# A change to a kernel

A Trainium2 kernel in raw Bass. Each change is traced through the code before it is run; then its result is given, and at the end why.

## The inputs

From the reference program:

~~~python
kernel_name = 'mk_macaron_d4_jaxref_r8_67c879'
~~~

The reference program's inputs, by name, type and shape:

~~~text
L0_attn_x: float32 [4, 512, 128]
L0_attn_Wc_down: float32 [128, 64]
L0_attn_Wq_up: float32 [64, 128]
L0_attn_Wkv_up: float32 [64, 16]
L0_attn_Wc_proj: float32 [128, 128]
L0_ffn_Wg: float32 [128, 8]
L0_ffn_bg: float32 [8]
L0_ffn_We: float32 [8, 128, 128]
L0_ffn_be: float32 [8, 128]
L1_attn_Wq: float32 [128, 128]
L1_attn_bq: float32 [128]
L1_attn_Wk: float32 [128, 128]
L1_attn_bk: float32 [128]
L1_attn_Wv: float32 [128, 128]
L1_attn_bv: float32 [128]
L1_attn_Wo: float32 [128, 128]
L1_attn_bo: float32 [128]
L1_ffn_W_r: float32 [128, 128]
L1_ffn_W_k: float32 [128, 128]
L1_ffn_W_v: float32 [128, 128]
L1_ffn_mu_r: float32 [128]
L1_ffn_mu_k: float32 [128]
L2_attn_Wq: float32 [128, 128]
L2_attn_bq: float32 [128]
L2_attn_Wk: float32 [128, 128]
L2_attn_bk: float32 [128]
L2_attn_Wv: float32 [128, 128]
L2_attn_bv: float32 [128]
L2_attn_Wf: float32 [16, 128]
L2_attn_bf: float32 [16]
L2_attn_Wo: float32 [128, 128]
L2_attn_bo: float32 [128]
L2_ffn_w_gate: int32 [384, 128]
L2_ffn_w_up: int32 [384, 128]
L2_ffn_w_down: int32 [128, 384]
L3_attn_time_decay: float32 [128]
L3_attn_time_first: float32 [128]
L3_attn_time_mix_k: float32 [128]
L3_attn_time_mix_v: float32 [128]
L3_attn_time_mix_r: float32 [128]
L3_attn_Wk: float32 [128, 128]
L3_attn_Wv: float32 [128, 128]
L3_attn_Wr: float32 [128, 128]
L3_attn_Wo: float32 [128, 128]
L3_ffn_Wqkv: float32 [6, 128, 3072]
L3_ffn_q_scale: float32 [6, 64]
L3_ffn_k_scale: float32 [6, 64]
L3_ffn_Wo: float32 [6, 1024, 128]
L3_ffn_ln_g: float32 [6, 128]
L3_ffn_ln_b: float32 [6, 128]
L3_ffn_W1: float32 [6, 128, 682]
L3_ffn_b1: float32 [6, 682]
L3_ffn_W2: float32 [6, 341, 128]
L3_ffn_b2: float32 [6, 128]
~~~

## The kernel

This version passes the check below. Parts that the changes do not touch are left out, as marked.

~~~python
from collections import namedtuple
from contextlib import ExitStack
import concourse.bass as bass
from concourse import mybir
F32 = mybir.dt.float32
BF16 = mybir.dt.bfloat16
I32 = mybir.dt.int32
ALU = mybir.AluOpType
ACT = mybir.ActivationFunctionType
AX = mybir.AxisListType
P = 128
NB, T = 4, 512
TILES = T // P
# ... lines 14 to 18 left out
DEPTH, LHEADS, LD, WIN = 6, 16, 64, 32
PAIRS = LHEADS // 2
# ... lines 21 to 31 left out
def program(nc, d, out, sublayers):
    with ExitStack() as ctx:
        def sb(name, shape, dt=F32):
            return ctx.enter_context(nc.sbuf_tensor(name, shape, dt))
        psum = ctx.enter_context(nc.psum_tensor("psum", [P, 8 * 512], F32))
# ... lines 37 to 447 left out
        uses = [(i, part) for i in range(ATTENDED + 1) for part in (0, 1, "turn", 2, 3)
                if (turn_of(i) is not None if part == "turn" else i < ATTENDED)]
# ... lines 450 to 590 left out
        def dense_mix_pe(pe, causal, group, part, N):
# ... lines 592 to 595 left out
            lo, hi = (middle, T) if part else (q0, middle)
            if lo == hi:
                return
            if part == 0:
# ... lines 600 to 785 left out
        def dense_dve(dve, u, q, causal, N):
            dense_prepare_dve(dve, q, causal, N)
            dve.wait_ge(da.max_zeroed, N.max_zeroed + 1)
            for i, part in uses:
                if part == "turn":
                    dense_lay_max_dve(dve, i, N)
                else:
                    dense_max_dve(dve, causal, i, part, N)
# ... lines 794 to 994 left out
            for b in range(NB):
                quad_scale_dve(dve, q, b, now(b))
                dve.wait_ge(qn.qn_normed, NB * q + b + 1)
                if b >= 1:
                    dve.wait_ge(tm.tm_mixed, 3 * b)
                nc.vector.tensor_tensor(tm_d, now(b), prev(b), ALU.subtract).then_inc(tm.tm_diff, 1)
                dve.wait_ge(tm.tm_diff, b + 1)
                for i, mu in enumerate((w.tm_mk, w.tm_mv, w.tm_mr)):
                    nc.vector.scalar_tensor_tensor(tm_in[:, b, i, :], tm_d, mu[:, 0:1], prev(b), ALU.mult, ALU.add).then_inc(tm.tm_mixed, 1)
            for b in range(NB):
                dve.wait_ge(tm.tm_ek_kept, b + 1)
                dve.wait_ge(tm.tm_v_ready, b + 1)
                nc.vector.tensor_tensor(tm_ekv[:, b, :], tm_bank("v", b), tm_ek[:, b, :], ALU.mult).then_inc(tm.tm_ekv_ready, 1)
            dve.wait_ge(tm.tm_edge, 1)
            step, steps = link(dve, tm.tm_step, 0)
            for b in range(NB):
                dve.wait_ge(tm.tm_ekv_ready, b + 1)
                if b >= 1:
                    dve.wait_ge(tm.tm_num_ready, b)
                for i, src in enumerate((tm_ekv, tm_ek)):
                    nc.vector.tensor_tensor_scan(state[:, i, 1:1 + T], ew[:, 0:1].broadcast_to([P, T]), src[:, b, :], 0.0, ALU.mult,
                                                 ALU.add).then_inc(tm.tm_scanned, 1)
                dve.wait_ge(tm.tm_scanned, 2 * b + 2)
                step(nc.vector.scalar_tensor_tensor(tm_den, tm_ek[:, b, :], eu[:, 0:1], state[:, 1, 0:T], ALU.mult, ALU.add))
                nc.vector.scalar_tensor_tensor(tm_num, tm_ekv[:, b, :], eu[:, 0:1], state[:, 0, 0:T], ALU.mult, ALU.add).then_inc(tm.tm_num_ready, 1)
                step(nc.vector.reciprocal(tm_inv, tm_den))
                dve.wait_ge(tm.tm_num_ready, b + 1)
                step(nc.vector.tensor_tensor(tm_num, tm_num, tm_inv, ALU.mult))
                dve.wait_ge(tm.tm_sr_kept, b + 1)
                nc.vector.tensor_tensor(tm_y[:, b, :], tm_num, tm_sr[:, b, :], ALU.mult).then_inc(tm.tm_y_ready, 1)
                if b >= 1:
                    time_residual_dve(dve, b - 1)
                dve.wait_ge(tm.tm_y_ready, b + 1)
            time_residual_dve(dve, NB - 1)
            assert steps[0] == TM_STEPS
        de = sems("deep_loaded_even deep_loaded_odd deep_pads_zeroed deep_shifted deep_tabs_ready deep_qk_ready deep_qk_squared "
                  "deep_sq_summed deep_clamped deep_sq_inv deep_inv_ready deep_rope_parts deep_summed deep_roped deep_turned deep_turn_kept "
                  "deep_v_ready deep_v_kept deep_v_moved_0 deep_v_moved_1 deep_v_moved_2 deep_v_moved_3 deep_scores_ready deep_max deep_less_max deep_exped deep_row_sum deep_row_inv "
                  "deep_probs_ready deep_probs_turned deep_probs_kept deep_pv_done deep_o_kept deep_attn_ready "
                  "deep_attn_added deep_ffn_shifted deep_mean_ready deep_centred deep_squared deep_var_ready deep_var_kept "
                  "deep_rstd_ready deep_rstd_spread deep_normed deep_affine deep_gate_ready deep_a_ready deep_gelu_done "
                  "deep_hidden_ready deep_ffn_ready deep_unit_end")
        deep_loaded = (de.deep_loaded_even, de.deep_loaded_odd)
        deep_v_moved = (de.deep_v_moved_0, de.deep_v_moved_1, de.deep_v_moved_2, de.deep_v_moved_3)
        MOVES = 4
        N_DEEP = 16 * len(layered)
        UNITS = DEPTH * NB
        ALL = UNITS * TILES
        LAST = 4 * (UNITS - 1) + 11
        top[0] = 0
        tabs = new(4, TILES, LD)
        qT = [new(PAIRS, P) for _ in range(2)]
        kT = new(PAIRS, WIN + T)
        V = new(T // WIN, T)
        qk_sq = new(2 * LHEADS, LD)
        turned = new(2 * LHEADS, LD)
        roped = [new(2 * LHEADS, LD) for _ in range(2)]
        probs = [new(PAIRS, 2, 2 * WIN) for _ in range(2)]
        probsT = new(2, T)
        oT = new(PAIRS, T)
        hidden = new(3, T)
        xs = [new(WIN + T) for _ in range(2)]
        h_low, h_rcp = new(2 * LHEADS), new(2 * LHEADS)
        h_inv = [new(2 * LHEADS) for _ in range(2)]
        row_max, row_sum, row_inv = (new(LHEADS) for _ in range(3))
        var = new(TILES)
        xf = xn[:, 0:T]
        dn = xc[:, :]
        DEEP_PADS = 4
        R = [P, LHEADS, 2 * WIN]
        flat = [half.rearrange("p a r c -> p (a r) c") for half in probs]
        scores = psum[:, 0:1024].rearrange("p (r a c) -> p a r c", r=2, c=2 * WIN)
        qk_half = psum[:, 1024:2048].rearrange("p (h d) -> p h d", d=LD)
        turns = psum[:, 2048:3072]
        HALVES = (slice(0, LHEADS), slice(LHEADS, 2 * LHEADS))
        def z_of(m):
            b = m % NB
            return z[:, b * T:(b + 1) * T]
        def layer_of(m):
            return deep_w[(m // NB) % 2]
# ... lines 1075 to 1081 stand in the diff
                pe.wait_ge(de.deep_o_kept, i - 1)
            elif j == 1:
                pe.wait_ge(de.deep_less_max, i)
            for jj in range(WPT):
                for r in range(2):
                    r64, kind = slice(64 * r, 64 * r + 64), 1 if t or jj else 0
# ... lines 1088 to 1099 stand in the diff
                        last = nc.tensor.matmul(bank(r)[32 * jj:32 * jj + 32, pair * 64:pair * 64 + 64],
# ... lines 1101 to 1107 stand in the diff
            if j + 1 < ALL:
                pe.wait_ge(de.deep_turn_kept, 2 * (i + 2))
            else:
                pe.wait_ge(de.deep_v_kept, i + 1)
            for m in range(PAIRS):
                last = nc.tensor.matmul(turns[:, m * P:(m + 1) * P], probs[j % 2][:, m, :, :], w.ident[:, :], start=True, stop=True,
                                        is_transpose=True)
            last.then_inc(de.deep_probs_turned, 1)
        def qk_pe(pe, c, a, half):
            i, unit_, t = c * ALL + a, a // TILES, a % TILES
            if half == 0:
                if t == 0:
                    pe.wait_ge(de.deep_shifted, 2 * (c * UNITS + unit_) + 2)
                    if unit_ % NB == 0:
                        loaded(pe, c, unit_)
                if a >= 1:
                    pe.wait_ge(de.deep_rope_parts, 4 * i)
            else:
                pe.wait_ge(de.deep_rope_parts, 4 * i + 2)
            wqkv = layer_of(unit_).wqkv
            for cc in range(2):
                last = nc.tensor.matmul(bank(2 + cc), xs[unit_ % 2][:, WIN + t * P:WIN + (t + 1) * P],
                                        wqkv[:, half * INNER + cc * 512:half * INNER + (cc + 1) * 512], start=True, stop=True)
            last.then_inc(de.deep_qk_ready, 1)
        def turn_pe(pe, c, a, half):
            i = c * ALL + a
            pe.wait_ge(de.deep_roped, 2 * i + half + 1)
            if half == 1:
                pe.wait_ge(de.deep_turn_kept, 2 * i + 1)
            elif a >= 1:
                pe.wait_ge(de.deep_v_kept, i)
            for m in range(PAIRS):
                h = LHEADS * half + 2 * m
                last = nc.tensor.matmul(turns[:, m * P:(m + 1) * P], roped[a % 2][:, h:h + 2, :], w.ident[:, :], start=True, stop=True,
                                        is_transpose=True)
            last.then_inc(de.deep_turned, 1)
        def value_pe(pe, c, a):
            i, unit_, t = c * ALL + a, a // TILES, a % TILES
            if a >= 1:
                pe.wait_ge(de.deep_probs_kept, i)
            vw = layer_of(unit_).wqkv[:, 2 * INNER:3 * INNER].rearrange("c (p r d) -> c r p d", r=2, d=LD)
            for q in range(2):
                wi = WPT * t + 2 * q + 1
                for r in range(2):
                    last = nc.tensor.matmul(turns[64 * r:64 * r + 64, q * 512:(q + 1) * 512],
                                            xs[unit_ % 2][:, WIN * wi:WIN * wi + 2 * WIN], vw[:, r, :, :], start=True, stop=True)
            last.then_inc(de.deep_v_ready, 1)
        def mix_open_pe(pe, c, j):
            i, t = c * ALL + j, j % TILES
            pe.wait_ge(de.deep_probs_kept, i + 1)
            pe.wait_ge(de.deep_v_kept, i + 1)
            pe.wait_ge(deep_v_moved[t], 16 * MOVES * (c * UNITS + j // TILES + 1))
            if j + 1 < ALL:
                pe.wait_ge(de.deep_less_max, i + 2)
            apart(pe)
            mix_pe(j, 0)
        def mix_close_pe(pe, c, j):
            mix_pe(j, 1).then_inc(de.deep_pv_done, 1)
        def mix_pe(j, part):
            t = j % TILES
            for pair in range(PAIRS // 2 * part, PAIRS // 2 * (part + 1), 2):
                for jj in range(WPT):
                    for odd in range(2):
                        for r in range(2):
                            side = r ^ odd
                            half, col = (pair + odd) // 4, (pair + odd) % 4 * P + jj * WIN
                            to = (pair // 2) * P + jj * WIN
                            last = nc.tensor.matmul(bank(odd)[64 * side:64 * side + 64, to:to + WIN],
                                                    V[64 * r:64 * r + 64, WPT * t + jj, (pair + odd) * 64:(pair + odd) * 64 + 64],
                                                    probsT[64 * r:64 * r + 64, half, col:col + WIN], start=True, stop=True)
            return last
        WO_FIRST = 3
        def wo_first_pe(pe, c, m):
            g_ = c * UNITS + m
            pe.wait_ge(de.deep_o_kept, TILES * (g_ + 1))
            if m >= 1:
                pe.wait_ge(de.deep_hidden_ready, 3 * (g_ - 1) + 2)
            wo = layer_of(m).wo
            for pair in range(WO_FIRST):
                nc.tensor.matmul(bank(6), wo[:, pair, :], oT[:, pair, :], start=(pair == 0), stop=False)
        def wo_rest_pe(pe, c, m):
            wo = layer_of(m).wo
            for pair in range(WO_FIRST, PAIRS):
                last = nc.tensor.matmul(bank(6), wo[:, pair, :], oT[:, pair, :], start=False, stop=(pair == PAIRS - 1))
            last.then_inc(de.deep_attn_ready, 1)
        def mean_pe(pe, c, m):
            g_ = c * UNITS + m
            if m >= 1:
                pe.wait_ge(de.deep_unit_end, g_)
            pe.wait_ge(de.deep_ffn_shifted, 2 * g_ + 2)
            nc.tensor.matmul(bank(7), w.avg[:, :], xf, start=True, stop=True).then_inc(de.deep_mean_ready, 1)
        def var_pe(pe, c, m):
            pe.wait_ge(de.deep_squared, c * UNITS + m + 1)
            for t in range(TILES):
                last = nc.tensor.matmul(bank(6)[:, t:t + 1], xc_sq[:, t * P:(t + 1) * P], w.avg[:, 0:1], start=True, stop=True)
            last.then_inc(de.deep_var_ready, 1)
        def spread_pe(pe, c, m):
            pe.wait_ge(de.deep_rstd_ready, c * UNITS + m + 1)
            for t in range(TILES):
                last = nc.tensor.matmul(bank(7)[:, t * P:(t + 1) * P], rstd[:, t:t + 1].broadcast_to([P, P]),
                                        w.ident[:, :], start=True, stop=True, is_transpose=True)
            last.then_inc(de.deep_rstd_spread, 1)
        def gate_pe(pe, c, m, j):
            g_ = c * UNITS + m
            if j < 2:
                pe.wait_ge(de.deep_affine, g_ + 1)
            else:
                pe.wait_ge(de.deep_gelu_done, 3 * g_ + 1)
            c0, rows = DIB[j]
            nc.tensor.matmul(bank(6 + j % 2)[0:rows, :], layer_of(m).w1[:, DI + c0:DI + c0 + rows], dn, start=True,
                             stop=True).then_inc(de.deep_gate_ready, 1)
        def a_pe(pe, c, m, j):
            g_ = c * UNITS + m
            if j < 2:
                pe.wait_ge(de.deep_gelu_done, 3 * g_ + 2 + j)
            else:
                pe.wait_ge(de.deep_hidden_ready, 3 * g_ + 1)
            c0, rows = DIB[j]
            nc.tensor.matmul(bank(7 - j % 2)[0:rows, :], layer_of(m).w1[:, c0:c0 + rows], dn, start=True,
                             stop=True).then_inc(de.deep_a_ready, 1)
        def down_pe(pe, c, m):
            pe.wait_ge(de.deep_hidden_ready, 3 * (c * UNITS + m) + 3)
            for j, (c0, rows) in enumerate(DIB):
                last = nc.tensor.matmul(bank(7), layer_of(m).w2[0:rows, j, :], hidden[0:rows, j, :], start=(j == 0), stop=(j == 2))
            last.then_inc(de.deep_ffn_ready, 1)
        def deep_pe(pe, c):
            for s in range(LAST + 1):
                n, t = s // TILES, s % TILES
                ending, begun = 0 <= n - 2 < UNITS, 0 <= n - 1 < UNITS
# ... lines 1237 to 1245 stand in the diff
                    gate_pe(pe, c, n - 2, 0)
                if t == 2 and ending:
                    a_pe(pe, c, n - 2, 2)
                if t == 3 and begun:
                    wo_rest_pe(pe, c, n - 1)
                if 0 <= s - 1 < ALL:
                    turn_pe(pe, c, s - 1, 0)
                if s < ALL:
                    qk_pe(pe, c, s, 1)
                if 0 <= s - 3 < ALL:
                    mix_open_pe(pe, c, s - 3)
                if t == 1 and ending:
                    gate_pe(pe, c, n - 2, 1)
                if 0 <= s - 1 < ALL:
                    turn_pe(pe, c, s - 1, 1)
                if t == 3 and begun:
                    mean_pe(pe, c, n - 1)
                if 0 <= s - 3 < ALL:
                    mix_close_pe(pe, c, s - 3)
                if t == 1 and ending:
                    gate_pe(pe, c, n - 2, 2)
                    a_pe(pe, c, n - 2, 0)
                if t == 2 and ending:
                    down_pe(pe, c, n - 2)
                if t == 2 and begun:
                    wo_first_pe(pe, c, n - 1)
                if 0 <= s - 2 < ALL:
                    probs_turn_pe(pe, c, s - 2)
                if t == 0 and ending:
                    spread_pe(pe, c, n - 2)
                if t == 1 and ending:
                    a_pe(pe, c, n - 2, 1)
        def square_act(act, c, a, half):
            i = c * ALL + a
            act.wait_ge(de.deep_qk_ready, 2 * i + half + 1)
            if a >= 1:
                act.wait_ge(de.deep_sq_summed, 2 * i - 1 + half)
            nc.scalar.activation(qk_sq[:, HALVES[half], :], qk_half, ACT.Square).then_inc(de.deep_qk_squared, 1)
        def norms_act(act, c, a):
            i = c * ALL + a
            act.wait_ge(de.deep_sq_inv, i + 1)
            if a >= 2:
                act.wait_ge(de.deep_roped, 2 * i - 2)
            nc.scalar.activation(h_inv[a % 2], h_rcp, ACT.Sqrt).then_inc(de.deep_inv_ready, 1)
        def turn_act(act, c, a, half):
            i, t = c * ALL + a, a % TILES
            act.wait_ge(de.deep_turned, 2 * i + half + 1)
            dst = kT[:, :, WIN + t * P:WIN + (t + 1) * P] if half else qT[a % 2]
            nc.scalar.activation(dst, turns.rearrange("p (c t) -> p c t", t=P), ACT.Copy).then_inc(de.deep_turn_kept, 1)
        def exp_act(act, c, j):
            act.wait_ge(de.deep_less_max, c * ALL + j + 1)
            nc.scalar.activation(probs[j % 2], probs[j % 2], ACT.Exp).then_inc(de.deep_exped, 1)
        def probs_act(act, c, j):
            i = c * ALL + j
            act.wait_ge(de.deep_probs_turned, i + 1)
            if j >= 1:
                act.wait_ge(de.deep_pv_done, i)
            nc.scalar.activation(probsT, turns.rearrange("p (h t) -> p h t", h=2), ACT.Copy).then_inc(de.deep_probs_kept, 1)
        def o_act(act, c, j):
            i, t = c * ALL + j, j % TILES
            act.wait_ge(de.deep_pv_done, i + 1)
            if j >= TILES:
                act.wait_ge(de.deep_attn_ready, i // TILES)
            nc.scalar.activation(oT[:, :, t * P:(t + 1) * P].rearrange("p (c o) t -> p o c t", o=2),
                                 psum[:, 0:1024].rearrange("p (o c t) -> p o c t", o=2, t=P), ACT.Copy).then_inc(de.deep_o_kept, 1)
        def value_act(act, c, a):
            i, t = c * ALL + a, a % TILES
            act.wait_ge(de.deep_v_ready, i + 1)
            if a >= TILES:
                act.wait_ge(de.deep_pv_done, i - TILES + 1)
            odd = V[:, WPT * t:WPT * (t + 1), :].rearrange("p (q o) v -> p q o v", o=2)[:, :, 1, :]
            nc.scalar.activation(odd, turns.rearrange("p (q v) -> p q v", q=2), ACT.Copy).then_inc(de.deep_v_kept, 1)
        def ln_square_act(act, c, m):
            act.wait_ge(de.deep_centred, c * UNITS + m + 1)
            nc.scalar.activation(xc_sq[:, :], xc[:, :], ACT.Square).then_inc(de.deep_squared, 1)
        def affine_act(act, c, m):
            if m % NB == 0:
                loaded(act, c, m)
            vec = layer_of(m).vec
            act.wait_ge(de.deep_normed, c * UNITS + m + 1)
# ... lines 1326 to 1361 left out
        def max_dve(dve, c, j):
            i = c * ALL + j
            dve.wait_ge(de.deep_scores_ready, i + 1)
            nc.vector.tensor_reduce(row_max, scores, AX.X, ALU.max).then_inc(de.deep_max, 1)
        def less_max_dve(dve, c, j):
# ... lines 1367 to 1370 left out
            nc.vector.tensor_tensor(probs[j % 2], scores, row_max.rearrange("p (a r o) -> p a r o", r=2, o=1).broadcast_to(
                [P, PAIRS, 2, 2 * WIN]), ALU.subtract).then_inc(de.deep_less_max, 1)
# ... lines 1373 to 1768 left out
def laid_out(np, v):
# ... lines 1770 to 1805 left out
    wo = v["L3_ffn_Wo"].reshape(DEPTH, PAIRS, 2, LD, P).copy()
    wo[:, 1::2] = wo[:, 1::2, ::-1]
    L["deep_wo"] = wo.reshape(DEPTH, PAIRS, P, P).transpose(0, 2, 1, 3)
# ... lines 1809 to 1836 left out
~~~

## The check

Each version is built for the chip and then run in the instruction-level simulator with its race detector on. The run must end, and the outputs must be finite and agree with the reference within bounds. A version can fail by a data race, a semaphore race, a deadlock, NaN or inf, wrong values, a read of memory that it has not written, or a refusal by the build. The simulator fills memory that was never written with NaN and refuses most reads of bytes that still belong to an earlier tile. The race detector takes semaphore waits and drains, with what follows from them, as order. Queue order serves between TensorE's matmuls and transposes, except in the row-tile case below; on another engine it does not order a compute instruction's write after an earlier compute instruction's read, whatever the distance. It also counts as data races, when nothing orders them, two engines on one PSUM bank and 32-partition quadrant, reads included; two matmuls from different row tiles of one tiling mode into one bank and quadrant; and two Pool instructions in which different Q7 cores both read or both write the same 16 partitions, the cores being counted from each operand's start partition. A wait on an engine's compute instruction covers its earlier compute instructions. Most reads of SBUF or PSUM bytes last written under another tensor's name are refused, padding included.

## Change 1, to the kernel above

~~~diff
--- before.py
+++ after.py
@@ -1075,7 +1075,7 @@
         def loaded(eng, c, m):
             layer = m // NB
             eng.wait_ge(deep_loaded[layer % 2], N_DEEP * (c * DEPTH // 2 + layer // 2 + 1))
-        def scores_open_pe(pe, c, j):
+        def scores_pe(pe, c, j):
             i, t = c * ALL + j, j % TILES
             pe.wait_ge(de.deep_turn_kept, 2 * i + 2)
             if j >= 2:
@@ -1088,12 +1088,7 @@
                     mask = maskb[r64, kind, :].rearrange("p (o c) -> p o c", o=1).broadcast_to([64, PAIRS, 2 * WIN])
                     nc.tensor.matmul(bank(r)[32 * jj:32 * jj + 32, :], identb[r64, 64 * r:64 * r + 32], mask, start=True,
                                      stop=False, skip_group_check=True)
-            scores_pe(j, 0)
-        def scores_close_pe(pe, c, j):
-            scores_pe(j, 1).then_inc(de.deep_scores_ready, 1)
-        def scores_pe(j, part):
-            t = j % TILES
-            for pair in range(PAIRS // 2 * part, PAIRS // 2 * (part + 1)):
+            for pair in range(PAIRS):
                 for jj in range(WPT):
                     for r in range(2):
                         r64, wi = slice(64 * r, 64 * r + 64), WPT * t + jj
@@ -1101,7 +1096,7 @@
                                                 qT[j % 2][r64, pair, jj * WIN:(jj + 1) * WIN],
                                                 kT[r64, pair, wi * WIN:(wi + 2) * WIN], start=False,
                                                 stop=(pair == PAIRS - 1), skip_group_check=True)
-            return last
+            last.then_inc(de.deep_scores_ready, 1)
         def probs_turn_pe(pe, c, j):
             i = c * ALL + j
             pe.wait_ge(de.deep_probs_ready, i + 1)
@@ -1237,9 +1232,8 @@
                 if s < ALL:
                     qk_pe(pe, c, s, 0)
                 if 0 <= s - 2 < ALL:
-                    scores_open_pe(pe, c, s - 2)
                     value_pe(pe, c, s - 2)
-                    scores_close_pe(pe, c, s - 2)
+                    scores_pe(pe, c, s - 2)
                 if t == 0 and ending:
                     var_pe(pe, c, n - 2)
                 if t == 1 and ending:
~~~

### Trace

1. Hunks in order.
 (a) `scores_open_pe` is renamed `scores_pe(pe, c, j)`; its waits on `deep_turn_kept`, `deep_o_kept` and `deep_less_max` stay at the head. It touches `bank(0)` and `bank(1)`.
 (b) The two halves over pairs 0-3 and 4-7 become one loop `for pair in range(PAIRS)`; operands are `qT[j % 2]` and `kT`, output banks 0 and 1.
 (c) `return last` becomes `last.then_inc(de.deep_scores_ready, 1)`.
 (d) In `deep_pe`, the order open, value, close becomes value, scores. `value_pe` writes `turns`, which is psum[2048:3072], banks 4 and 5.

2. Merged loop. Before, parts 0 and 1 covered pairs 0..3 and 4..7; now 0..7. For each pair, jj is 0..3 and r is 0..1, so there are 64 matmuls after the 8 mask matmuls. Output columns are pair*64 to pair*64+64: pair 0 gives 0:64 and pair 7 gives 448:512, inside one bank. `t` is set on the first line of the function, and `kind` and `wi` use it. The mask matmul has `start=True` on each 32-partition quadrant and writes all 512 columns, so the later `start=False` matmuls add onto the mask, the same sum as before. `last` is the matmul of pair 7, jj=3, r=1. Matmuls complete in program order, so its increment covers all 64. One increment per tile, as before.

3. Could row tiles collide in the merged loop? r=0 reads partitions 0:64 and writes bank 0; r=1 reads 64:128 and writes bank 1. Each bank gets a single row tile, so queue order serves. Against `mix_pe`, which writes banks 0 and 1 from both row tiles: scores of j follow the `deep_o_kept` wait for j >= 2, and `mix_open_pe` waits `deep_less_max` and calls `apart(pe)`. Both remain. Closed.

4. Could the new order deadlock? `value_pe` for a waits `deep_probs_kept >= i`, fed by `probs_act(i-1)`. That needs `probs_turn_pe(i-1)`, issued at the end of step s-1, and `deep_pv_done >= i-1`, whose last mix is tile i-2, closed at step s-1. Both lie earlier on TensorE. At s=10, a=8 it needs probs_turn(7) from step 9 and mix(6) from step 9. The scores waits come later on the queue than before, and nothing in `value_pe` waits for scores. The full ACT order is left out, but no printed wait makes a cycle.

5. The waits that `value_pe` used to inherit. Before, the queue held `pe.wait_ge(de.deep_turn_kept, 2 * i + 2)` ahead of it. That count means ACT finished `turn_act(a, 1)`, which reads `turns` in `nc.scalar.activation(dst, turns.rearrange(...)`. Question: is that read still ordered before the value matmuls overwrite banks 4 and 5?

6. Middle trip, s=10, a=8, c=0. At the end of step 9, `probs_turn_pe(7)` runs `pe.wait_ge(de.deep_turn_kept, 2 * (i + 2))` with i=7, so 18. The value write needs 2*8+2 = 18. That wait is earlier on the TensorE queue, so the read is ordered. `deep_probs_kept >= 8` orders the later ACT read of the transposed probabilities. Closed for a >= 1.
 Last trip, a=ALL-1=95 at s=97: `probs_turn_pe(94)` has j+1=95 < 96 and waits 2*96 = 192 = 2*95+2. Closed.

7. First trip, a=0 at s=2, c=0. At s=1, `turn_pe(0, 0)` writes `turns`, `qk_pe(1, 1)` follows, then `turn_pe(0, 1)` waits `deep_turn_kept >= 1` and writes `turns` again. At the end of s=1, `if 0 <= s - 2 < ALL` is false (s-2 = -1), so no `probs_turn_pe` supplies a wait. At s=2 come `qk_pe(2, 0)`, then `value_pe(0)`. The guard `if a >= 1` skips its only wait. The wait for count 2 now sits behind the value matmuls, in `scores_pe(0)`.

8. Does the wait of `qk_pe(2, 0)` close it? It is `deep_rope_parts >= 8`, the four products of tile 1. They need `deep_qk_ready` of tile 1, whose second half is `qk_pe(1, 1)`, issued before `turn_pe(0, 1)`. ACT and the rope code both read `qk_half`, and two engines may not read one PSUM bank and quadrant together, so the products probably follow `square_act(1, 1)`. That would bring in `turn_act(0, 1)` only if ACT issues it before `square_act(1, 1)`. TensorE produces the square's input before the turn's, which suggests the other order. The rope and ACT issue lines are left out, so this path cannot be settled from print.

9. Other routes for a=0. `deep_roped >= 2`, awaited by `turn_pe(0, 1)`, is the producer of that turn and precedes the ACT read. `deep_shifted` is awaited only at t == 0. `h_inv` and `norms_act(1)` feed `deep_roped` for tile 1, which `turn_pe(1, 0)` awaits after the value matmuls. No printed wait between `turn_pe(0, 1)` and `value_pe(0)` names `deep_turn_kept >= 2`. For c=1, a=0, the same gap recurs.

10. What the overlap would be: ACT reads banks 4 and 5 over all partitions while TensorE writes 64-partition halves of the same banks. The Trainium skill's PSUM page states that a TensorE write with a ScalarE read on one bank and quadrant collides, and that the hardware does not arbitrate. An overwritten half would also put values of V into `kT`.

11. Other moved reads: `value_pe` reads `xs` and `wqkv`. Tile 0's shift and weight load were awaited by `qk_pe(0, 0)` at s=0, and the `deep_v_ready` count is unchanged. `turn_pe(1, 0)` still waits `deep_v_kept >= 1` before reusing `turns`. Closed.

12. Weighing. The merge, counts and banks hold, and every trip with a >= 1 is ordered by the `probs_turn_pe` wait. The first trip loses its only printed order between the ACT read of `turns` and the value matmuls; only the unseen ACT order could restore it. The forecast is a data race on PSUM banks 4 and 5 at a=0, with a moderate chance that the ACT order covers it.

Verdict before the run: it fails with a data race (chance of passing: 35 in 100).

### Result

The version failed with a data race.

~~~text
PsumBankConflict: PSUM bank conflict (core 0): PE WRITE(psum) and the earlier Activation READ(psum) both use PSUM bank 4, partitions 0-31, and nothing orders them: the earlier instruction is Activation instruction #732 and engine PE is only synchronized with Activation instructions through #731.
Prior Instruction I-48893 : ACT Activation wait:S[deep_turned]>=2 out=[dt.float32@arena_set+3104:[[39860, 128], [544, 8], [1, 128]]] in=[dt.float32@psum_set+2048:[[4096, 128], [1, 1024]], 0, 1, 0] func=ActivationFunctionType.Copy  update:S[deep_turn_kept]++1
Current Instruction I-9960 :  PE Matmult out=[dt.float32@psum_set+2048:[[4096, 64], [1, 512]]] in=[dt.float32@deep_wqkv_0_set+2048:[[3072, 128], [128, 8], [1, 64]], dt.float32@arena_set+32544:[[39860, 128], [1, 64]]] start_tensor_calc=True stop_tensor_calc=True tile_size=(128, 64) tile_position=(0, 0) 
~~~

## Trying a fix

Step 7 found this fault. Prior `I-48893` is `turn_act(0, 1)`, waiting `deep_turned` >= 2 and reading `turns`; current `I-9960` is `value_pe(0)`'s first matmul into bank 4. TensorE knows Activation only through #731, not #732. `value_pe` must itself wait `deep_turn_kept` for `2 * i + 2`.

~~~diff
--- before.py
+++ after.py
@@ -1141,4 +1141,5 @@
             if a >= 1:
                 pe.wait_ge(de.deep_probs_kept, i)
+            pe.wait_ge(de.deep_turn_kept, 2 * i + 2)
             vw = layer_of(unit_).wqkv[:, 2 * INNER:3 * INNER].rearrange("c (p r d) -> c r p d", r=2, d=LD)
             for q in range(2):
~~~

The unconditional wait orders both turn reads of the tile before the value matmuls, for a=0 in either c too. It cannot newly deadlock: the old order had this wait just ahead of them, and the next turn, `turn_pe(a + 1, 0)`, is still issued later, so no uncounted increment comes early. The `deep_o_kept` and `deep_less_max` waits stay behind the value matmuls, which touch neither banks 0 and 1 nor `probs`. Left-out DVE lines relying on them are a small risk. Chance of passing: 91 in 100.

The patched version passed the check.

The pass confirms that the wait in `value_pe` restores the missing order, and the change's order, value before scores, and its merged loop stay, so the patch cures the fault. For a >= 1 the wait adds no order, as step 6 shows, and the later one in `scores_pe` now repeats it. No other printed place needs mending. The patched version was not run on a chip.

## Why change 1 failed

In the passing kernel `scores_open_pe` ran first on the TensorE queue, and its wait on `deep_turn_kept` covered the copy out of `turns` for `value_pe` too. The check asks for such an order between two engines on one bank and quadrant, reads included. The Trainium skill's PSUM page says that the chip does not arbitrate there, so a chip is exposed to a collision error or wrong `kT` values; not run.

The trace in hindsight. Step 7 decided it: on the first trip no `probs_turn_pe` comes before, and the `if a >= 1` guard skips the only wait in `value_pe`.

Steps 8 and 12 left open whether the order on ACT, on lines left out, might cover the copy; the result settles that it did not. Step 4's freedom from deadlock also rested partly on that order, and the patched version's pass bears it out. Step 6's numbers hold: 2 * (7 + 2) = 18 = 2 * 8 + 2, and 2 * (94 + 2) = 192 = 2 * 95 + 2.

To carry over. When a block is moved ahead of another on one engine's queue, list the waits it inherited from that other block and test the first trip, where guards such as `if a >= 1` and missing earlier pipeline stages may leave nothing else to order its reads and writes.
